# A change to a kernel

A Trainium2 kernel in raw Bass. Each change is traced through the code before it is run; then its result is given, and at the end why.

## The inputs

From the reference program:

~~~python
kernel_name = 'mk_adaln_d2_jaxref_r8_2b1cf7'
~~~

The reference program's inputs, by name, type and shape:

~~~text
L0_attn_query: float32 [4, 1024, 128]
L0_attn_Wq: float32 [128, 128]
L0_attn_bq: float32 [128]
L0_attn_Wk: float32 [128, 128]
L0_attn_bk: float32 [128]
L0_attn_Wv: float32 [128, 128]
L0_attn_bv: float32 [128]
L0_attn_Wo: float32 [128, 128]
L0_attn_bo: float32 [128]
L0_ffn_Wr: float32 [128, 8]
L0_ffn_br: float32 [8]
L0_ffn_W1: float32 [8, 128, 512]
L0_ffn_b1: float32 [8, 512]
L0_ffn_W2: float32 [8, 512, 128]
L0_ffn_b2: float32 [8, 128]
L0_c: float32 [4, 128]
L0_wmod: float32 [128, 768]
L1_attn_Wd_q_w: float32 [128, 64]
L1_attn_Wd_q_b: float32 [64]
L1_attn_Wu_q_w: float32 [64, 128]
L1_attn_Wu_q_b: float32 [128]
L1_attn_Wq_r_w: float32 [64, 128]
L1_attn_Wq_r_b: float32 [128]
L1_attn_Wk_r_w: float32 [128, 128]
L1_attn_Wk_r_b: float32 [128]
L1_attn_Wd_kv_w: float32 [128, 64]
L1_attn_Wd_kv_b: float32 [64]
L1_attn_Wu_k_w: float32 [64, 128]
L1_attn_Wu_k_b: float32 [128]
L1_attn_Wu_v_w: float32 [64, 128]
L1_attn_Wu_v_b: float32 [128]
L1_attn_Wo_w: float32 [128, 128]
L1_attn_Wo_b: float32 [128]
L1_ffn_router_w: float32 [16, 128]
L1_ffn_gate_up_proj: float32 [16, 128, 256]
L1_ffn_down_proj: float32 [16, 128, 128]
L1_ffn_shared_gate_w: float32 [512, 128]
L1_ffn_shared_up_w: float32 [512, 128]
L1_ffn_shared_down_w: float32 [128, 512]
L1_c: float32 [4, 128]
L1_wmod: float32 [128, 768]
~~~

## The kernel

This version passes the check below. Parts that the changes do not touch are left out, as marked.

~~~python
from contextlib import ExitStack
import concourse.bass as bass
import numpy as np
from concourse import mybir
F32, BF16, I32 = mybir.dt.float32, mybir.dt.bfloat16, mybir.dt.int32
ALU = mybir.AluOpType
ACT = mybir.ActivationFunctionType
AX = mybir.AxisListType
P = 128
B, L = 4, 1024
TB = L // P
NT = B * TB
# ... lines 13 to 30 left out
    def __init__(self, eng, sem, base=0):
        self.eng, self.sem, self.base, self.n = eng, sem, base, 0
# ... lines 33 to 61 left out
    def sem(self, name):
        self.sems.append(self.nc.alloc_semaphore(self.prefix + name, next(self.numbers)))
        return self.sems[-1]
def wait_apart(eng, sem, value, least=1):
# ... lines 66 to 71 left out
        body(i, False)
def ends_apart(eng, body):
    body(0, True)
    with eng.Fori(1, B - 1) as b:
        body(b, False)
    body(B - 1, False)
def bounded_gate_on(eng, link, M, tmp, l, g):
    gv, s, a = M.mod[:, l, :, g * P:(g + 1) * P], tmp[:, 0:B, :], tmp[:, B:2 * B, :]
    link(eng.tensor_scalar(s, gv, 0.0, 2.0, ALU.is_ge, ALU.mult))
    link(eng.tensor_scalar(s, s, -1.0, None, ALU.add))
    link(eng.tensor_tensor(a, s, gv, ALU.mult))
    link(eng.tensor_scalar(a, a, 0.25, None, ALU.max))
    link(eng.tensor_tensor(gv, s, a, ALU.mult))
def variance_and_mean(dve, link, M, tiles, var_ready, sign=1.0):
    st, d, v, mean = M.stats[:, tiles, :], M.ln_d[:, tiles], M.ln_v[:, tiles], M.mean[:, tiles]
    link(dve.tensor_tensor(d, st[:, :, 1], st[:, :, 4], ALU.subtract))
    link(dve.scalar_tensor_tensor(out=v, in0=d, scalar=P / 4.0, in1=d, op0=ALU.mult, op1=ALU.mult))
    link(dve.tensor_tensor(v, v, st[:, :, 2], ALU.add))
    link(dve.tensor_tensor(v, v, st[:, :, 5], ALU.add))
    dve.tensor_scalar(v, v, 1.0 / P, LN_EPS, ALU.mult, ALU.add).then_inc(var_ready, 1)
    link(dve.tensor_tensor(mean, st[:, :, 1], st[:, :, 4], ALU.add))
    link(dve.tensor_scalar(mean, mean, 0.5 * sign, None, ALU.mult))
def turn_order():
    order = [("xT", 0, 0), ("xT", 0, 1)]
    for b in range(-1, B + 1):
        if 0 <= b < B:
            order += [("ctxT", b, 0), ("ctxT", b, 1)]
        if 0 <= b - 1:
            order += [("hT", b - 1, 0), ("hT", b - 1, 1)]
        if 0 <= b - 1:
            order.append(("logits", b - 1, 0))
# ... lines 103 to 111 stand in the diff
        stats_ready, rstd_ready, norm1, norm2_dve, norm2_act = (n.sem("stats_ready"), n.sem("rstd_ready"), n.sem("norm1"),
                                                                n.sem("norm2_dve"), n.sem("norm2_act"))
        act_step, nbq_ready, nbq = n.sem("act_step"), n.sem("nbq_ready"), n.sb("nbq", [P, 1])
        t_mm, t_out, var_ready = n.sem("t_mm"), n.sem("t_out"), n.sem("var_ready")
        q_mm, q_act, phiq_ready = n.sem("q_mm"), n.sem("q_act"), n.sem("phiq_ready")
        kv_mm, kv_out, k_act, phik_ready = n.sem("kv_mm"), n.sem("kv_out"), n.sem("k_act"), n.sem("phik_ready")
        s_mm, sm_ready, num_mm, ctx_ready = n.sem("s_mm"), n.sem("sm_ready"), n.sem("num_mm"), n.sem("ctx_ready")
        wog_ready, bog_added, o_mm, x_added, h_ready = n.sem("wog_ready"), n.sem("bog_added"), n.sem("o_mm"), n.sem("x_added"), n.sem("h_ready")
        psT = [n.ps(f"psT{i}", [P, 512]) for i in range(2)]
        psQ = n.ps("psQ", [P, 512])
        psKV = [n.ps(f"psKV{i}", [P, 512]) for i in range(2)]
        psC = [n.ps(f"psC{i}", [P, 512]) for i in range(3)]
        wmod0, cT = n.sb("wmod0", [P, 6 * P]), n.sb("cT", [P, 2, B])
        e, sc, scb0 = n.sb("sig_e", [P, 2, B]), n.sb("silu_c", [P, 2, B]), n.sb("silu_c_bc", [P, B, P])
        tmp = n.sb("tmp", [P, 2 * B, P])
        var_d, nmr = n.sb("var_d", [P, TB]), n.sb("nmr", [P, NT])
        hT, hT2 = n.sb("hT", [P, L]), n.sb("hT2", [P, L])
        eq, rq, phiq = [v[:].rearrange("p c t -> p (c t)").bitcast(F32) for v in M.Q]
        ek, phik = [v[:].rearrange("p c t -> p (c t)").bitcast(F32).rearrange("p (t e) -> p t e", e=P) for v in M.K[:2]]
        kvb = n.sb("kvb", [P, TB, 2 * P + 1])
        NW = P + H
        sm = n.sb("sm", [P, NW])
        groups = ((0, 3), (3, 6), (6, 8))
        NG = len(groups)
        rden = n.sb("rden", [P, TB, H])
        ctx, ctxT = n.sb("ctx", [P, TB, P]), n.sb("ctxT", [P, L])
        wog, bog = n.sb("wog", [P, B, P]), n.sb("bog", [P, B, P])
        half = [slice(0, 4), slice(4, 8)]
        cols = [slice(0, 512), slice(512, 1024)]
        qkv = [(M.ident, D["ident"]), (M.wq0, D["wq0"]), (M.bq0, D["bq0"]), (M.wkv0, D["wkv0"]),
               (M.bkv0, D["bkv0"].partition_broadcast(P))]
# ... lines 143 to 160 left out
        with nc.Block() as block:
            @block.sync
            def _(sp):
# ... lines 164 to 185 left out
            def _(pool):
                link = Link(pool, pool_step)
                def first_rstd(b):
                    pool.wait_ge(var_ready, 1 if b == 0 else 2)
                    pool.tensor_tensor(M.rstd[:, tiles_of(b)], M.ln_v[:, tiles_of(b)], M.half[:, 0:TB], ALU.pow).then_inc(rstd_ready, 1)
                def second_rstd(b):
# ... lines 192 to 202 left out
                        link(pool.tensor_scalar(v, v, 1.0 / P, LN_EPS, ALU.mult, ALU.add))
                    else:
                        pool.wait_ge(var_ready, 3)
                    link(pool.tensor_tensor(r, v, M.half[:, 0:TB], ALU.pow))
                    link(pool.tensor_tensor(nmr[:, tiles_of(b)], mean, r, ALU.mult))
                    pool.tensor_scalar(nmr[:, tiles_of(b)], nmr[:, tiles_of(b)], -1.0, None, ALU.mult).then_inc(rstd_ready, 1)
                for b in range(B):
                    first_rstd(b)
                pool.wait_ge(mod_out, 2 * B)
                bounded_gate_on(pool, link, M, tmp, 0, GA)
                pool.wait_ge(ld_o, 16 * (len(outer) + EARLY_LOADS))
                ga = M.mod[:, 0, :, GA * P:(GA + 1) * P]
                pool.tensor_tensor(wog[:], M.wo0[:].unsqueeze(1).to_broadcast([P, B, P]), ga, ALU.mult).then_inc(wog_ready, 1)
                link(pool.tensor_tensor(bog[:], M.bo0[:].unsqueeze(1).to_broadcast([P, B, P]), ga, ALU.mult))
                def add_bias(b):
                    pool.wait_ge(norm1, 2 * b + 2)
                    xb = M.x[:, tiles_of(b), :]
                    pool.tensor_tensor(xb, xb, bog[:, b, :].unsqueeze(1).to_broadcast([P, TB, P]), ALU.add).then_inc(bog_added, 1)
                for b in range(B - 1):
                    add_bias(b)
                cb = M.mod[:, 0, :, CB * P:(CB + 1) * P]
                pool.tensor_scalar(cb, cb, 1.0, None, ALU.add).then_inc(mod_ready, 1)
                second_rstd(0)
                add_bias(B - 1)
                for b in range(1, B):
                    second_rstd(b)
                last = M.h[:, tiles_of(B - 1), :]
                pool.wait_ge(t_mm, at["hT", B - 1, 1] + 1)
                link(pool.tensor_tensor(last, last, M.mod[:, 0, B - 1, CB * P:(CB + 1) * P].unsqueeze(1).to_broadcast([P, TB, P]), ALU.mult))
                pool.tensor_tensor(last, last, M.mod[:, 0, B - 1, SB * P:(SB + 1) * P].unsqueeze(1).to_broadcast([P, TB, P]),
                                   ALU.add).then_inc(h_ready, 1)
# ... lines 234 to 239 stand in the diff
                    return ins
                def variance(tiles, last):
                    st, d, v, mean = M.stats[:, tiles, :], M.ln_d[:, tiles], M.ln_v[:, tiles], M.mean[:, tiles]
                    link(last)
                    dve.tensor_tensor(mean, st[:, :, 1], st[:, :, 4], ALU.add)
                    link(dve.tensor_tensor(d, st[:, :, 1], st[:, :, 4], ALU.subtract))
                    dve.tensor_scalar(mean, mean, 0.5, None, ALU.mult)
                    link(dve.scalar_tensor_tensor(out=v, in0=d, scalar=P / 4.0, in1=d, op0=ALU.mult, op1=ALU.mult))
                    link(dve.tensor_tensor(v, v, st[:, :, 2], ALU.add))
                    link(dve.tensor_tensor(v, v, st[:, :, 5], ALU.add))
                    dve.tensor_scalar(v, v, 1.0 / P, LN_EPS, ALU.mult, ALU.add).then_inc(var_ready, 1)
                def first_stats(b):
                    dve.wait_ge(ld_x[b], 16)
                    return stats(range(b * TB, (b + 1) * TB))
                def normalise1(b):
                    dve.wait_ge(rstd_ready, b + 1)
                    for t in range(TB):
                        i = b * TB + t
                        ins = dve.tensor_scalar(M.h[:, i, :], M.x[:, i, :], M.mean[:, i:i + 1], M.rstd[:, i:i + 1], ALU.subtract, ALU.mult)
                        if t % 4 == 3:
                            ins.then_inc(norm1, 1)
                def normalise2(b):
                    dve.wait_ge(rstd_ready, B + b + 1)
                    dve.wait_ge(t_mm, at["xT", b, 1] + 1)
                    for t in range(4):
                        i = b * TB + t
                        ins = dve.tensor_scalar(M.h[:, i, :], M.x[:, i, :], M.mean[:, i:i + 1], M.rstd[:, i:i + 1], ALU.subtract, ALU.mult)
                    ins.then_inc(norm2_dve, 1)
                def summary(b):
                    dve.wait_ge(s_mm, b + 1)
                    if b >= 1:
                        dve.wait_ge(num_mm, NG * b)
                    dve.tensor_tensor(sm[:, 0:P], psC[2][:, 0:P], M.blockmask[:], ALU.mult).then_inc(sm_ready, 1)
                    dve.tensor_scalar(sm[:, P:NW], M.headmask[:], psC[2][:, P:P + 1], None, ALU.mult).then_inc(sm_ready, 1)
                def context(b, g):
# ... lines 275 to 278 left out
                    nd = psC[g][:, 0:(t1 - t0) * NW].rearrange("p (t f) -> p t f", f=NW)
# ... lines 280 to 308 left out
                def add_output(b, j):
# ... lines 310 to 312 left out
                    dve.tensor_tensor(xj, xj, psC[j][:].rearrange("p (t f) -> p t f", t=4), ALU.add).then_inc(x_added, 1)
# ... lines 314 to 337 left out
                first_stats(2)
                variance(slice(TB, NT), first_stats(3))
                dve.tensor_copy(M.scb1[:], sc[:, 1, :].unsqueeze(2).to_broadcast([P, B, P]))
                dve.tensor_copy(M.sc1[:], sc[:, 1, :])
                dve.tensor_copy(M.identb[:], M.ident[:])
                for b in range(-1, B + 1):
                    now, ahead = 0 <= b < B, b + 1 < B
                    if now:
                        if b == 0:
                            dve.wait_ge(ld_o, 16 * (len(outer) + EARLY_LOADS))
                        summary(b)
                    if ahead:
                        bias_kv(b + 1, 0)
                        bias_kv(b + 1, 1)
                    if now:
                        for g in range(NG):
                            context(b, g)
                    if ahead:
                        bias_kv(b + 1, 2)
                        bias_kv(b + 1, 3)
                        positive_k(b + 1, 0)
                    if b + 2 < B:
                        normalise1(b + 2)
                    if b >= 1:
                        normalise2(b - 1)
                    if ahead:
                        positive_q(b + 1)
                        positive_k(b + 1, 1)
                    if now:
                        add_output(b, 0)
                        second_stats(b, 0)
# ... lines 369 to 375 stand in the diff
                        modulate(b - 1)
            @block.scalar
            def _(act):
                def turned(kind, b, j):
                    u = at[kind, b, j]
                    act.wait_ge(t_mm, u + 1)
                    return psT[u % 2]
                def turn_hT(b, j):
                    ps = turned("xT", b, j)
                    if b == 0:
                        act.wait_ge(modcol_ready, 1)
                    else:
                        act.wait_ge(kv_mm, 4 * b)
                    act.activation(hT[:, cols[j]], ps[:], ACT.Identity, bias=M.modcol[:, 0, 0, b:b + 1],
                                   scale=M.modcol[:, 0, 1, b:b + 1]).then_inc(t_out, 1)
                def turn_hT2(b, j):
                    ps = turned("hT", b, j)
                    if b >= 1:
                        act.wait_ge(t_mm, at["logits", b - 1, 0] + 1)
                    act.activation(hT2[:, cols[j]], ps[:], ACT.Identity, bias=M.modcol[:, 0, 2, b:b + 1],
                                   scale=M.modcol[:, 0, 3, b:b + 1]).then_inc(t_out, 1)
                def turn_context(b, j):
                    ps = turned("ctxT", b, j)
                    if b >= 1:
                        act.wait_ge(o_mm, 2 * (b - 1) + j + 1)
                    act.activation(ctxT[:, cols[j]], ps[:], ACT.Copy).then_inc(t_out, 1)
                def keep_logits(b):
                    ps = turned("logits", b, 0)
                    act.activation(M.lg0[:, tiles_of(b), :].rearrange("p t e -> p (t e)"), ps[:, 0:TB * E0], ACT.Copy).then_inc(t_out, 1)
                def exponent_q(b, j):
                    act.wait_ge(q_mm, 2 * b + j + 1)
# ... lines 407 to 427 left out
                def modulation(u):
                    b, (c0, c1) = mod_parts(u)
                    act.wait_ge(mod_mm, u + 1)
                    act.activation(M.mod[:, 0, b, c0:c1], psC[u % 3][:, 0:c1 - c0], ACT.Copy).then_inc(mod_out, 1)
# ... lines 432 to 438 left out
                for b in range(-1, B + 1):
                    now, ahead = 0 <= b < B, b + 1 < B
# ... lines 441 to 443 left out
                    if now:
# ... lines 445 to 448 left out
                    if now:
# ... lines 450 to 461 left out
            def _(pe):
                def bank(kind, b, j):
# ... lines 464 to 467 left out
                def turn(kind, b, j):
                    ps = bank(kind, b, j)
# ... lines 470 to 483 left out
                def logits(b):
                    ps = bank("logits", b, 0)
# ... lines 486 to 503 left out
                        t = 2 * q + i
                        mm = pe.matmul(psKV[k % 2][:, i * 256:(i + 1) * 256], hT[:, t * P:(t + 1) * P], M.wkv0[:], start=True, stop=True)
                    mm.then_inc(kv_mm, 1)
                def summary(b):
                    if b == 0:
                        pe.wait_ge(mod_out, 6)
                    else:
                        pe.wait_ge(ctx_ready, NG * b)
                    for t in range(TB):
                        if t % 4 == 0:
                            pe.wait_ge(phik_ready, 2 * b + t // 4 + 1)
                        mm = pe.matmul(psC[2][:, 0:P + 1], phik[:, t, :], kvb[:, t, P:2 * P + 1], start=(t == 0), stop=(t == TB - 1))
                    mm.then_inc(s_mm, 1)
                def numerators(b, g):
                    if g == 0:
                        pe.wait_ge(phiq_ready, b + 1)
                        pe.wait_ge(sm_ready, 2 * b + 2)
                    if g < 2:
                        if b == 0:
                            pe.wait_ge(mod_out, 7 + g)
                        else:
                            pe.wait_ge(x_added, 2 * (b - 1) + g + 1)
                    t0, t1 = groups[g]
                    for t in range(t0, t1):
                        mm = pe.matmul(psC[g][:, (t - t0) * NW:(t - t0 + 1) * NW], phiq[:, t * P:(t + 1) * P], sm[:], start=True, stop=True)
                    mm.then_inc(num_mm, 1)
                def output(b, j):
                    if b == 0 and j == 0:
                        pe.wait_ge(wog_ready, 1)
                    pe.wait_ge(t_out, at["ctxT", b, j] + 1)
                    pe.wait_ge(ctx_ready, NG * b + j + 1)
                    for t in range(4):
# ... lines 536 to 541 stand in the diff
                    mm = pe.matmul(psKV[0][:, i * B:(i + 1) * B], wmod0[:, j * P:(j + 1) * P], sc[:, 0, :], start=True, stop=True)
                mm.then_inc(col_mm, 1)
                pe.wait_ge(sc_ready, 2)
                for u in range(2 * B):
                    b, (c0, c1) = mod_parts(u)
                    if u >= 3:
                        pe.wait_ge(mod_out, u - 2)
                    pe.matmul(psC[u % 3][:, 0:c1 - c0], scb0[:, b, :], wmod0[:, c0:c1], start=True, stop=True).then_inc(mod_mm, 1)
                    if u == TURN_AFTER[0]:
                        pe.wait_ge(ld_qkv, 16 * len(qkv))
                        turn("xT", 0, 0)
                    if u == TURN_AFTER[1]:
                        turn("xT", 0, 1)
                for b in range(-1, B + 1):
                    now, ahead = 0 <= b < B, b + 1 < B
                    if now:
                        summary(b)
                    if ahead:
                        keys(b + 1, 0)
                        keys(b + 1, 1)
                    if now:
                        for g in range(NG):
                            numerators(b, g)
                    if ahead:
                        queries(b + 1, 0)
                        keys(b + 1, 2)
                        keys(b + 1, 3)
                    if now:
                        turn("ctxT", b, 0)
                    if ahead:
# ... lines 572 to 582 stand in the diff
                        logits(b - 1)
                    if b + 2 < B:
                        turn("xT", b + 2, 0)
                        turn("xT", b + 2, 1)
class Dispatch:
    def __init__(self, n, M, E, NS, psR, psN, psI, ohlo, others=0):
        self.others = others
        self.M, self.E, self.NS, self.psR, self.psN, self.psI, self.ohlo = M, E, NS, psR, psN, psI, ohlo
        self.oh_ready, self.cnt_ready, self.tot_mm, self.rank_mm = (n.sem("oh_ready"), n.sem("cnt_ready"),
                                                                    n.sem("tot_mm"), n.sem("rank_mm"))
        self.hi_ready, self.who_ready, self.lo_ready, self.inv_mm = (n.sem("hi_ready"), n.sem("who_ready"),
                                                                     n.sem("lo_ready"), n.sem("inv_mm"))
        self.idx_ready, self.expert_ready, self.slot_ready = n.sem("idx_ready"), n.sem("expert_ready"), n.sem("slot_ready")
        self.t1, self.oh = n.sb("t1", [P, NT, E]), n.sb("oh", [P, NT, E], BF16)
        self.first, self.posf = n.sb("first", [P, NT]), n.sb("posf", [P, NT])
        self.cntp = n.sb("cntp", [P, E], BF16)
        self.cz = [n.sb(f"cz{i}", [P, E // 2 + E]) for i in range(3)]
        self.starts, self.cnti = n.sb("starts", [P, E]), n.sb("cnti", [P, E], I32)
        self.cmp, self.cmps = n.sb("cmp", [1, NS, E]), n.sb("cmps", [1, NS])
        self.hii, self.hif, self.lof = n.sb("hii", [P, NT], I32), n.sb("hif", [P, NT]), n.sb("lof", [P, NT])
        self.ohhi, self.who = n.sb("ohhi", [P, NT, NS], BF16), n.sb("who", [P, NT, 2, NS], BF16)
        if others:
            self.lof_ready, self.apart_ready, self.lo_act = n.sem("lof_ready"), n.sem("apart_ready"), n.sem("lo_act")
            self.nlof = n.sb("nlof", [P, NT])
            self.apart = [n.sb(f"apart{i}", [P, NT // 4, P], BF16) for i in range(2)]
        self.tile_row = n.sb("tile_row", [P, NS])
    def per_tile(self, v):
        return v.unsqueeze(2).to_broadcast([P, NT, self.E])
    def per_expert(self, v, k=NT):
        return v.unsqueeze(1).to_broadcast([v.shape[0], k, self.E])
    def clear(self, dve, link):
        for z in self.cz[:-1]:
# ... lines 615 to 639 left out
    def positions(self, dve, link):
# ... lines 641 to 646 left out
        dve.tensor_copy(self.M.slot[:], self.posf[:]).then_inc(self.slot_ready, 1)
        dve.wait_ge(self.slot_ready, 1)
    def tiles(self, dve, link):
        M, NS = self.M, self.NS
# ... lines 651 to 693 left out
    def ranks(self, pe):
# ... lines 695 to 698 left out
        pe.matmul(self.psN[:, 0:E], self.M.onesb[:], self.cntp[:], start=True, stop=True).then_inc(self.tot_mm, 1)
        for d in range(1, NT):
            mm = pe.matmul(self.psR[:, d * E:NT * E], self.M.onesb[:], flat[:, 0:(NT - d) * E], start=False, stop=(d == NT - 1))
# ... lines 702 to 718 left out
def phase_ffn0(nc, D, M):
    E, NS = E0, NS0
    with Names(nc, "f0_") as n:
# ... lines 722 to 724 left out
        mod_mm, mod_out = n.sem("mod_mm"), n.sem("mod_out")
# ... lines 726 to 731 left out
        banks = [n.ps(f"bank{i}", [P, 512]) for i in range(4)]
        mod_ps = [n.ps(f"mod_ps{i}", [P, 1024]) for i in range(2)]
        psX, ps1 = banks[0:2], banks[2:4]
        psY = [mod_ps[1][:, i * 512:(i + 1) * 512] for i in range(2)]
# ... lines 736 to 744 left out
        disp = Dispatch(n, M, E, NS, banks[0], banks[1], banks[2], ohlo, 2)
        def row_tile(k):
            return M.h[:, k, :] if k < NT else spare[:, k - NT, :]
        with nc.Block() as block:
            @block.sync
            def _(sp):
# ... lines 751 to 771 left out
            def _(pool):
# ... lines 773 to 788 left out
                pool.wait_ge(mod_out, B)
# ... lines 790 to 798 left out
            def _(act):
                def modulated(b):
                    act.wait_ge(mod_mm, b + 1)
                    act.activation(M.mod[:, 1, b, :], mod_ps[b % 2][:, 0:6 * P], ACT.Copy).then_inc(mod_out, 1)
# ... lines 803 to 826 left out
            def _(dve):
# ... lines 828 to 851 left out
                clear_heads(dve, M)
                expert = {}
                for k in range(NS + LAG_Y):
                    if 1 <= k < NS + 1:
                        j = k - 1
                        if j % GT == 0:
                            fetch(nc, M, mybir.EngineType.DVE, expert, j, E)
                        dve.wait_ge(mm1_done, j + 1)
                        if j >= RING:
                            dve.wait_ge(h1T_ready, j - RING + 1)
                        bias = M.b10[:, bass.ds(expert[j], 1), :].rearrange("p o c -> p (o c)").unsqueeze(2).to_broadcast([P, FC0, P])
                        dve.tensor_tensor(h1[j % RING][:], ps1[j % 2][:].rearrange("p (c t) -> p c t", t=P), bias, ALU.add).then_inc(h1_ready, 1)
                    if k >= LAG_Y:
                        j = k - LAG_Y
                        dve.wait_ge(mm2_done, j + 1)
                        if j >= 2 * GT and j % GT == 0:
                            dve.wait_ge(put[j // GT % 2], (j // GT // 2) * 16)
                        dve.tensor_tensor(y[j // GT % 2][:, j % GT, :], psY[j % 2][:, 0:P],
                                          M.b20[:, bass.ds(expert[j], 1), :].rearrange("p o f -> p (o f)"),
                                          ALU.add).then_inc(y_ready, 1)
            @block.tensor
            def _(pe):
                def modulation_of(b):
                    if b >= 2:
                        pe.wait_ge(mod_out, b - 1)
                    for c0, c1 in ((0, 512), (512, 6 * P)):
                        mm = pe.matmul(mod_ps[b % 2][:, c0:c1], M.scb1[:, b, :], M.wmod1[:, c0:c1], start=True, stop=True)
                    mm.then_inc(mod_mm, 1)
                modulation_of(0)
                modulation_of(1)
                for i, j in enumerate((SA, CA, SB, CB)):
# ... lines 883 to 888 stand in the diff
                expert = {}
# ... lines 890 to 895 stand in the diff
                        fetch(nc, M, mybir.EngineType.PE, expert, k, E)
                    if q == 0:
                        pe.wait_ge(first[k], 16)
                        if k >= 2:
                            pe.wait_ge(x0T_ready, k - 1)
                        pe.transpose(psX[k % 2][:, 0:P], row_tile(k), M.ident[:]).then_inc(x0_T, 1)
                    elif k < NS and k % GT == 0:
                        pe.wait_ge(got[q], 16 * GT)
                        if q <= 2:
                            pe.wait_ge(x0T_ready, GT)
                        else:
                            pe.wait_ge(xT_ready, q - 2)
                        for t in range(GT):
                            mm = pe.transpose(psX[q % 2][:, t * P:(t + 1) * P], row_tile(k + t), M.ident[:])
                        mm.then_inc(x_T, 1)
                    if 1 <= k < NS + 1:
                        j = k - 1
                        if j < GT:
                            pe.wait_ge(x0T_ready, j + 1)
                        elif j % GT == 0:
                            pe.wait_ge(xT_ready, j // GT)
                        if j >= 2:
                            pe.wait_ge(h1_ready, j - 1)
                        elif j == 1:
                            pe.wait_ge(modcol_ready, 1)
                        pe.wait_ge(w1_in[j % RING], 16 * (j // RING + 1))
                        for c in range(FC0):
                            mm = pe.matmul(ps1[j % 2][:, c * P:(c + 1) * P], w1[j % RING][:, c * P:(c + 1) * P], xT[j // GT % 2][:, j % GT, :],
                                           start=True, stop=True)
                        mm.then_inc(mm1_done, 1)
                    if k >= LAG_Y:
# ... lines 927 to 934 left out
def fetch(nc, M, kind, expert, j, E):
    _, values = nc.values_load_multi_w_load_instructions(
# ... lines 937 to 963 left out
    M.Q = [n.sb(f"Q{i}", [P, 2, L], BF16) for i in range(NBUF)]
    M.K = [n.sb(f"K{i}", [P, 2, L], BF16) for i in range(NBUF)]
    M.V = [n.sb(f"V{i}", [P, KC, VC + VW], F32) for i in range(NBUF)]
    M.mx = [n.sb(f"mx{i}", [P, QUAD, 4]) for i in range(2)]
    M.mr = n.sb("mr", [P, QUAD * 4])
    M.mp = n.sb("mp", [P, P // (QUAD * 4), QUAD * 4], BF16)
# ... lines 970 to 975 left out
def phase_project_attention1(nc, D, M):
    NM, BORROWED = 2 * B, 3
    with Names(nc, "p1_") as n:
        ld, ld_ones, ones_set = n.sem("ld_rope"), n.sem("ld_ones"), n.sem("ones_set")
        dve_step, pool_step, var_ready, rstd_ready = n.sem("dve_step"), n.sem("pool_step"), n.sem("var_ready"), n.sem("rstd_ready")
# ... lines 981 to 1003 left out
        psT, psC = psA[1][:, 0:512], psA[1][:, 512:1024]
# ... lines 1005 to 1022 left out
        with nc.Block() as block:
            @block.sync
            def _(sp):
# ... lines 1026 to 1069 left out
            def _(pool):
# ... lines 1071 to 1078 left out
                def rstd(c):
                    tiles = slice(4 * c, 4 * c + 4)
                    pool.wait_ge(var_ready, c + 1)
# ... lines 1082 to 1120 left out
            def _(dve):
                link = Link(dve, dve_step)
                def combine(c):
# ... lines 1124 to 1142 left out
                    dve.tensor_scalar(v, v, 1.0 / P, LN_EPS, ALU.mult, ALU.add).then_inc(var_ready, 1)
# ... lines 1144 to 1190 left out
            def _(act):
                def normalise(m):
                    act.wait_ge(rstd_ready, m + 1)
                    if m >= 2:
                        act.wait_ge(xn_T, m - 1)
                    for t in range(4):
                        i = 4 * m + t
                        ins = act.activation(xn[m % 2][:, t, :], M.x[:, i, :], ACT.Identity, bias=nmr[:, i:i + 1], scale=M.rstd[:, i:i + 1])
                    ins.then_inc(xn_ready, 1)
                def modulated(m):
                    act.wait_ge(xn_T, m + 1)
                    if m >= 2:
                        act.wait_ge(k_mm, m - 1)
                    act.activation(hT[m % 2], psT, ACT.Identity, bias=M.modcol[:, 1, 0, m // 2:m // 2 + 1],
                                   scale=M.modcol[:, 1, 1, m // 2:m // 2 + 1]).then_inc(hT_ready, 1)
                def reduced(m):
                    act.wait_ge(ct_mm, m + 1)
                    act.activation(ctT[m % 2], psT, ACT.Identity, bias=M.bcol1[:, 0:1]).then_inc(ct_ready, 1)
                def values(m):
                    act.wait_ge(v_mm, m + 1)
                    if m % 2 == 0 and m >= 4:
                        act.wait_ge(v_stored[m // 2 % 2], 64 * (m // 4))
                    act.activation(vout[m // 2 % 2][:, 4 * (m % 2):4 * (m % 2) + 4, :, 0:HD], psC.rearrange("p (t h d) -> p t h d", t=4, h=H),
                                   ACT.Copy).then_inc(v_out, 1)
                def split(m, qk):
                    j = slice((m % 2) * 512, (m % 2) * 512 + 512)
                    act.wait_ge(full_ready[qk], m + 1)
                    if m % 2 == 0 and m >= 4:
                        act.wait_ge(qk_stored[qk][m // 2 % 2], 16 * STORES[qk] * (m // 4))
                    act.activation(parts[m // 2 % 2][0][:, qk, j], full[:, qk, :], ACT.Copy).then_inc(part1[qk], 1)
                def second(m, qk):
                    j = slice((m % 2) * 512, (m % 2) * 512 + 512)
                    act.wait_ge(rest1[qk], m + 1)
# ... lines 1224 to 1231 stand in the diff
                    values(m)
                    if m + 1 < NM:
                        reduced(m + 1)
                    split(m, 0)
                    second(m, 0)
                    if m + 2 < NM:
                        normalise(m + 2)
                    split(m, 1)
                    second(m, 1)
                def turned(v):
                    k = turn_at(v)
                    act.wait_ge(s_mm, k + 1)
                    if v >= 1:
                        act.wait_ge(m_stored, 16 * v)
                    act.activation(mT[:], psS[k % 3][:].bitcast(BF16)[0:MROWS * QUAD * 4, 0:P], ACT.Copy).then_inc(s_out, 1)
                def evacuate(u):
                    act.wait_ge(pv_done, 2 * KC * (u + 1))
                    if u == BORROWED:
                        for i in range(2):
                            for qk in range(2):
                                act.wait_ge(qk_stored[qk][i], 16 * STORES[qk] * (B // 2))
                            act.wait_ge(v_stored[i], 16 * 4 * (B // 2))
                    act.activation(M.attn[:, u, :], acc[:], ACT.Copy).then_inc(acc_out, 1)
                turned(0)
                for s in range(NSTEPS):
                    if s >= 2:
                        act.wait_ge(pv_done, 2 * (s - 1))
                    for j in range(QUAD):
                        k = score_at(s, j)
                        act.wait_ge(s_mm, k + 1)
                        act.activation(pt[s % 2][:, head_at(s, j), :], psS[k % 3][:], ACT.Exp,
                                       scale=INV_SCALE).then_inc(s_out, 1)
                    if s % KC == 0 and s >= 1:
                        evacuate(s // KC - 1)
                    if s % KC == TURN and s // KC + 1 < NUNITS:
                        turned(s // KC + 1)
                evacuate(NUNITS - 1)
            @block.tensor
            def _(pe):
                def turn(m):
                    pe.wait_ge(xn_ready, m + 1)
                    if m >= 1:
                        pe.wait_ge(ct_ready, m)
                    for t in range(4):
                        mm = pe.transpose(psT[:, t * P:(t + 1) * P], xn[m % 2][:, t, :], M.ident[:])
                    mm.then_inc(xn_T, 1)
                def reduce(m):
                    pe.wait_ge(hT_ready, m + 1)
# ... lines 1280 to 1287 stand in the diff
                    if m >= 1:
                        pe.wait_ge(full_ready[0], m)
                    for k in range(3):
                        mm = pe.matmul(psR[0][k], M.wuq1[:, k * P:(k + 1) * P], ct, start=True, stop=True)
                    mm.then_inc(u_mm, 1)
                    if m + 1 < NM:
                        turn(m + 1)
                    if m >= 1:
                        pe.wait_ge(v_out, m)
                    for t in range(4):
                        mm = pe.matmul(psC[:, t * P:(t + 1) * P], ct[:, t * P:(t + 1) * P], M.wukv1[:, P:2 * P], start=True, stop=True)
                    mm.then_inc(v_mm, 1)
                    if m + 1 < NM:
                        reduce(m + 1)
                    if m >= 1:
                        pe.wait_ge(full_ready[1], m)
                    else:
                        pe.wait_ge(bv_ready, 2)
                    pe.matmul(psR[1][0], M.wukv1[:, 0:P], ct, start=True, stop=True)
                    for k in range(2):
                        mm = pe.matmul(psR[1][1 + k], M.wkr1[:, k * P:(k + 1) * P], h, start=True, stop=True)
                    mm.then_inc(k_mm, 1)
                def a_part(s, t, c):
                    g, w = s // GSTEPS, s % GSTEPS
                    half, pair, qt = w // KC, (w % KC) // 4, w % 4
                    q0, rows = (half * 4 + qt) * P, slice(64 * t, 64 * t + KROWS)
                    if w == 0 and t == 0 and c == 0:
                        pe.wait_ge(group_in[g % NBUF], (g // NBUF + 1) * GROUP_IN)
                    if c == 0 and s == 0 and t == 0:
                        pe.wait_ge(full_ready[0], NM)
                    elif c == 0 and s == 0:
                        pe.wait_ge(ct_ready, NM)
# ... lines 1320 to 1338 left out
                    if k >= 3:
                        pe.wait_ge(s_out, k - 2)
                    pe.matmul(psS[k % 3][:], K[g % NBUF][rows, h // 2, kc * P:(kc + 1) * P],
                              Q[g % NBUF][rows, h // 2, half * 512:(half + 1) * 512],
                              start=True, stop=True).then_inc(s_mm, 1)
                def values(s, part):
                    g, kc = s // GSTEPS, s % KC
                    if part == 0:
                        pe.wait_ge(s_out, score_at(s, QUAD - 1) + 1)
                    if kc == 0 and part == 0 and s >= KC:
                        pe.wait_ge(acc_out, s // KC)
                    cols = slice(part * 256, (part + 1) * 256)
                    for h in range(QUAD):
                        mm = pe.matmul(acc[VW * h:VW * (h + 1), cols], V[g % NBUF][:, kc, h * (HD + 1):h * (HD + 1) + VW],
                                       pt[s % 2][:, h, cols], start=(kc == 0 and part == 0), stop=(kc == KC - 1),
                                       tile_position=(0, VW * h), skip_group_check=True)
                    mm.then_inc(pv_done, 1)
                for s in range(AHEAD):
                    for t in range(2):
                        a_part(s, t, 0)
                        a_part(s, t, 1)
                    if s == KC:
                        pe.wait_ge(full_ready[1], NM)
                        turn(0)
                for s in range(NSTEPS + 1):
                    for t in range(2):
                        for c in range(2):
                            if s + AHEAD < NSTEPS:
                                a_part(s + AHEAD, t, c)
                            if s < NSTEPS:
                                scores(s, 2 * t + c)
                        if t == 1 and s % KC == TURN and s // KC + 1 < NUNITS:
# ... lines 1371 to 1379 stand in the diff
        o_mm, added, wog_ready, pool_step, dve_step = n.sem("o_mm"), n.sem("added"), n.sem("wog_ready"), n.sem("pool_step"), n.sem("dve_step")
        bog_added, stats_ready, rstd_ready = n.sem("bog_added"), n.sem("stats_ready"), n.sem("rstd_ready")
        var_d = n.sb("var_d", [P, TB])
        psN = [n.ps(f"psN{i}", [P, 1024]) for i in range(2)]
        psC = [n.ps(f"psC{i}", [P, 512]) for i in range(2)]
        psO = [n.ps(f"psO{i}", [P, 512]) for i in range(2)]
        NP = NT // 2
        wog, bog = n.sb("wog", [P, B, P]), n.sb("bog", [P, B, P])
        rden = [n.sb(f"rden{i}", [P, 2, H]) for i in range(2)]
        ctx = [n.sb(f"ctx{i}", [P, 2, P]) for i in range(2)]
        ctxT = [n.sb(f"ctxT{i}", [P, 2 * P]) for i in range(2)]
        with nc.Block() as block:
            @block.gpsimd
            def _(pool):
                link = Link(pool, pool_step)
                def rstd(b):
                    tiles = slice(b * TB, (b + 1) * TB)
                    st, v, mean, r = M.stats[:, tiles, :], M.ln_v[:, tiles], M.mean[:, tiles], M.rstd[:, tiles]
                    pool.wait_ge(stats_ready, b + 1)
                    link(pool.tensor_tensor(var_d[:], st[:, :, 1], st[:, :, 4], ALU.subtract))
                    pool.tensor_tensor(mean, st[:, :, 1], st[:, :, 4], ALU.add)
                    link(pool.tensor_tensor(v, var_d[:], var_d[:], ALU.mult))
                    link(pool.tensor_scalar(v, v, P / 4.0, None, ALU.mult))
                    pool.tensor_scalar(mean, mean, -0.5, None, ALU.mult)
                    link(pool.tensor_tensor(v, v, st[:, :, 2], ALU.add))
                    link(pool.tensor_tensor(v, v, st[:, :, 5], ALU.add))
                    link(pool.tensor_scalar(v, v, 1.0 / P, LN_EPS, ALU.mult, ALU.add))
                    link(pool.tensor_tensor(r, v, M.half[:, tiles], ALU.pow))
                    pool.tensor_tensor(M.nmr[:, tiles], mean, r, ALU.mult).then_inc(rstd_ready, 1)
                ga = M.mod[:, 1, :, GA * P:(GA + 1) * P]
                pool.tensor_tensor(wog[:], M.wo1[:].unsqueeze(1).to_broadcast([P, B, P]), ga, ALU.mult).then_inc(wog_ready, 1)
                link(pool.tensor_tensor(bog[:], M.bo1[:].unsqueeze(1).to_broadcast([P, B, P]), ga, ALU.mult))
# ... lines 1412 to 1417 left out
            def _(pe):
                for k in range(NP + 2):
# ... lines 1420 to 1440 left out
                    if 1 <= k <= NP:
# ... lines 1442 to 1445 left out
                        for t in range(2):
                            mm = pe.transpose(psC[j % 2][:, t * P:(t + 1) * P], ctx[j % 2][:, t, :], M.ident[:])
                        mm.then_inc(ctx_T, 1)
                        if j == NP - 1:
                            keep_clock(pe, M, psN[0], 6)
                keep_clock(pe, M, psN[0], 20)
            @block.scalar
            def _(act):
# ... lines 1454 to 1456 left out
                for j in range(NP):
# ... lines 1458 to 1460 left out
                    act.activation(ctxT[j % 2][:], psC[j % 2][:, 0:2 * P], ACT.Copy).then_inc(ctxT_ready, 1)
# ... lines 1462 to 1465 left out
            def _(dve):
# ... lines 1467 to 1499 left out
        self.M, self.banks = M, banks
# ... lines 1501 to 1514 left out
        M, c, f = self.M, k // FCS, k % FCS
# ... lines 1516 to 1560 left out
        M = self.M
# ... lines 1562 to 1569 left out
def phase_ffn1(nc, D, M):
    E, NS, NC = E1, NS1, 2 * B
    with Names(nc, "f1_") as n:
        var_ready, rstd_ready = n.sem("var_ready"), n.sem("rstd_ready")
# ... lines 1574 to 1586 left out
        banks = [n.ps(f"bank{i}", [P, 512]) for i in range(8)]
# ... lines 1588 to 1591 left out
        disp = Dispatch(n, M, E, NS, banks[0], banks[1], banks[2], [big[:, q * 8:(q + 1) * 8, :] for q in range(4)])
# ... lines 1593 to 1605 left out
        with nc.Block() as block:
            @block.sync
            def _(sp):
# ... lines 1609 to 1630 left out
            def _(pool):
                link = Link(pool, pool_step)
                pool.wait_ge(var_ready, 1)
# ... lines 1634 to 1669 left out
            def _(act):
# ... lines 1671 to 1720 left out
            def _(dve):
                link = Link(dve, dve_step)
                variance_and_mean(dve, link, M, slice(NT - TB, NT), var_ready, -1.0)
# ... lines 1724 to 1816 left out
            def _(pe):
# ... lines 1818 to 1839 left out
                keep_clock(pe, M, banks[7], 8)
                turn(1)
                logits(0)
                keep_clock(pe, M, banks[7], 8)
                turn(2)
                logits(1)
                keep_clock(pe, M, banks[7], 8)
                turn(3)
                logits(2)
                keep_clock(pe, M, banks[7], 8)
# ... lines 1850 to 1935 left out
def declare(nc, M):
    M.x = M.sb("x", [P, NT, P])
    M.stats = M.sb("stats", [P, NT, 6])
    M.ln_d, M.ln_v = M.sb("ln_d", [P, NT]), M.sb("ln_v", [P, NT])
    M.mean, M.rstd, M.half = M.sb("mean", [P, NT]), M.sb("rstd", [P, NT]), M.sb("half", [P, NT])
    M.mod = M.sb("mod", [P, 2, B, 6 * P])
    M.modcol = M.sb("modcol", [P, 2, 4, B])
    M.trib, M.onesb, M.laneb = M.sb("trib", [P, P], BF16), M.sb("onesb", [P, P], BF16), M.sb("laneb", [P, P], BF16)
    M.nmr = M.sb("nmr_l1", [P, NT])
    M.gate, M.zeros = M.sb("gate", [P, NT]), M.sb("zeros", [P, P])
    M.slot, M.expert = M.sb("slot", [P, NT], I32), M.sb("expert", [1, NS1], I32)
    M.result1 = nc.dram_tensor("result1", [NS1 * P, P], F32).ap()
    M.hrows0 = nc.dram_tensor("hrows0", [NT * P, P], F32).ap()
    M.result0 = nc.dram_tensor("result0", [NS0 * P, P], F32).ap()
    M.gidx = M.sb("gidx", [P, NS1], I32)
    M.lane, M.pcol, M.ip1 = M.sb("lane", [P, P]), M.sb("pcol", [P, 1]), M.sb("ip1", [P, NT])
    M.h_stored = M.sem("h_stored")
    M.qk_rows = [nc.dram_tensor(f"{x}_rows", [B * H, KROWS, L], BF16).ap() for x in "qk"]
    M.v_rows = nc.dram_tensor("v_rows", [NGRP, P, KC, VC], F32).ap()
    M.m_rows = nc.dram_tensor("m_rows", [2, MROWS * QUAD * 4, P], BF16).ap()
    M.ident, M.identb = M.sb("ident", [P, P]), M.sb("identb", [P, P], BF16)
    M.wq0, M.wkv0, M.wo0 = M.sb("wq0", [P, P]), M.sb("wkv0", [P, 2 * P]), M.sb("wo0", [P, P])
    M.bq0, M.bkv0, M.bo0 = M.sb("bq0", [P, 1]), M.sb("bkv0", [P, 2 * P]), M.sb("bo0", [P, P])
    M.blockmask, M.headmask = M.sb("blockmask", [P, P]), M.sb("headmask", [P, H])
    M.tri = M.sb("tri", [P, P])
    M.idents, M.tiles = M.sb("idents", [P, E1]), M.sb("tiles", [P, NS1])
    M.wr0, M.br0 = M.sb("wr0", [P, E0]), M.sb("br0", [P, E0])
    M.wd1, M.wuq1, M.wukv1, M.wkr1 = (M.sb("wd1", [P, 2 * DR]), M.sb("wuq1", [P, 3 * P]),
                                      M.sb("wukv1", [P, 2 * P]), M.sb("wkr1", [P, 2 * P]))
    M.bcol1 = M.sb("bcol1", [P, 8])
    M.wo1, M.bo1 = M.sb("wo1", [P, P]), M.sb("bo1", [P, P])
    M.wr1 = M.sb("wr1", [P, E1])
def declare_experts0(M, n):
    M.w20 = n.sb("w20", [P, E0, FC0, P])
    M.b10, M.b20 = n.sb("b10", [P, E0, FC0]), n.sb("b20", [P, E0, P])
def declare_experts1(M, n):
    M.wgu1, M.wdn1 = n.sb("wgu1", [P, E1, 2 * F1]), n.sb("wdn1", [P, E1, P])
    M.wsg1, M.wsd1 = n.sb("wsg1", [P, 2 * FS]), n.sb("wsd1", [P, FCS, P])
# ... lines 1974 to 2032 left out
~~~

## The check

Each version is built for the chip and then run in the instruction-level simulator with its race detector on. The run must end, and the outputs must be finite and agree with the reference within bounds. A version can fail by a data race, a semaphore race, a deadlock, NaN or inf, wrong values, a read of memory that it has not written, or a refusal by the build. The simulator fills memory that was never written with NaN and refuses most reads of bytes that still belong to an earlier tile.

## Change 1, to the kernel above

~~~diff
--- before.py
+++ after.py
@@ -103,9 +103,13 @@
         if b + 2 < B:
             order += [("xT", b + 2, 0), ("xT", b + 2, 1)]
     return {use: u for u, use in enumerate(order)}
+def keep_clock(pe, M, bank, n):
+    for _ in range(n):
+        pe.matmul(bank[:, 0:P], M.onesb[:], M.onesb[:], start=True, stop=True)
 def phase_front(nc, D, M):
     at = turn_order()
     with Names(nc, "fr_") as n:
+        ones_there = n.sem("ones_there")
         ld_c, ld_x, ld_qkv, ld_o, ld_later = n.sem("ld_c"), [n.sem(f"ld_x{b}") for b in range(B)], n.sem("ld_qkv"), n.sem("ld_o"), n.sem("ld_later")
         sig_exp, dve_step, pool_step, sc_ready = n.sem("sig_exp"), n.sem("dve_step"), n.sem("pool_step"), n.sem("sc_ready")
         col_mm, modcol_ready, mod_mm, mod_out, mod_ready = n.sem("col_mm"), n.sem("modcol_ready"), n.sem("mod_mm"), n.sem("mod_out"), n.sem("mod_ready")
@@ -234,6 +238,7 @@
             @block.vector
             def _(dve):
                 link = Link(dve, dve_step)
+                dve.memset(M.onesb[:], 1.0).then_inc(ones_there, 1)
                 def stats(tiles):
                     for i in tiles:
                         ins = dve.bn_stats(M.stats[:, i, :], M.x[:, i, :])
@@ -369,7 +374,6 @@
                         add_output(b, 1)
                         second_stats(b, 1)
                     if b == B:
-                        dve.memset(M.onesb[:], 1.0)
                         dve.tensor_copy(M.trib[:], M.tri[:])
                         dve.tensor_copy(M.laneb[:], M.lane[:])
                     if 1 <= b < B:
@@ -536,6 +540,7 @@
                         i = 4 * j + t
                         mm = pe.matmul(psC[j][:, t * P:(t + 1) * P], ctxT[:, i * P:(i + 1) * P], wog[:, b, :], start=True, stop=True)
                     mm.then_inc(o_mm, 1)
+                pe.wait_ge(ones_there, 1)
                 pe.wait_ge(ld_c, 32)
                 pe.wait_ge(sc_ready, 1)
                 for i, j in enumerate((SA, CA, SB, CB)):
@@ -572,11 +577,14 @@
                         queries(b + 1, 1)
                     if now:
                         turn("ctxT", b, 1)
+                        keep_clock(pe, M, psC[2], 14)
                         output(b, 0)
                         output(b, 1)
                     if b >= 1:
+                        keep_clock(pe, M, psC[2], 8 if now else 36)
                         turn("hT", b - 1, 0)
                         turn("hT", b - 1, 1)
+                        keep_clock(pe, M, psC[2], 12)
                     if b >= 1:
                         if b == 1:
                             pe.wait_ge(ld_o, 16 * (len(outer) + EARLY_LOADS))
@@ -883,6 +891,9 @@
                     mm = pe.matmul(banks[3][:, i * B:(i + 1) * B], M.wmod1[:, j * P:(j + 1) * P], M.sc1[:], start=True, stop=True)
                 mm.then_inc(col_mm, 1)
                 disp.ranks(pe)
+                pe.wait_ge(mod_out, 1)
+                pe.wait_ge(disp.slot_ready, 1)
+                keep_clock(pe, M, mod_ps[0], 52)
                 disp.inverse(pe)
                 modulation_of(2)
                 modulation_of(3)
@@ -890,6 +901,7 @@
                 pe.wait_ge(disp.expert_ready, 1)
                 pe.wait_ge(disp.idx_ready, 1)
                 pe.wait_ge(mod_out, B)
+                keep_clock(pe, M, mod_ps[0], 16)
                 for k in range(NS + LAG_Y):
                     q = k // GT
                     if k < NS and k % GT == 0:
@@ -1224,8 +1236,8 @@
                     act.activation(parts[m // 2 % 2][1][:, qk, j], rest[:, qk, :], ACT.Copy).then_inc(part2[qk], 1)
                 normalise(0)
                 modulated(0)
+                reduced(0)
                 normalise(1)
-                reduced(0)
                 for m in range(NM):
                     if m + 1 < NM:
                         modulated(m + 1)
@@ -1280,8 +1292,12 @@
                     pe.matmul(psT, M.wd1[:], hT[m % 2], start=True, stop=True).then_inc(ct_mm, 1)
                 pe.wait_ge(bv_ready, 1)
                 pe.matmul(psR[1][0][:, 0:P], bvs[:], M.wo1[:], start=True, stop=True).then_inc(bias_mm, 1)
+                pe.wait_ge(var_ready, 1)
+                keep_clock(pe, M, psC, 48)
                 turn(0)
+                keep_clock(pe, M, psC, 12)
                 reduce(0)
+                keep_clock(pe, M, psC, 10)
                 for m in range(NM):
                     ct, h = ctT[m % 2], hT[m % 2]
                     pe.wait_ge(ct_ready, m + 1)
@@ -1371,9 +1387,6 @@
                             turn(s // KC + 1)
                         if s >= 1:
                             values(s - 1, t)
-def keep_clock(pe, M, bank, n):
-    for _ in range(n):
-        pe.matmul(bank[:, 0:P], M.onesb[:], M.onesb[:], start=True, stop=True)
 def phase_output1(nc, D, M):
     with Names(nc, "o1_") as n:
         num_T, ctx_ready, ctx_T, ctxT_ready = n.sem("num_T"), n.sem("ctx_ready"), n.sem("ctx_T"), n.sem("ctxT_ready")
~~~

### Trace

1. Hunks in order.
- `keep_clock` moves ahead of `phase_front`; body unchanged: n matmuls into `bank[:, 0:P]` from `M.onesb`.
- `phase_front` gains semaphore `ones_there`.
- The vector block starts with `dve.memset(M.onesb[:], 1.0).then_inc(ones_there, 1)`; the memset at `b == B` goes.
- The front's PE waits `ones_there` before `ld_c`.
- PE writes `psC[2][:, 0:P]` 14 times after `turn("ctxT", b, 1)`, 8 or 36 times before `turn("hT", b - 1, 0)`, and 12 times after the hT turns.
- `phase_ffn0`: waits `mod_out` 1 and `slot_ready` 1, then 52 writes to `mod_ps[0]`; 16 more after `mod_out` B.
- `phase_project_attention1`, scalar: `reduced(0)` now precedes `normalise(1)`.
- Same phase, PE: waits `var_ready` 1, then 48, 12 and 10 writes to `psC`.
- The old definition of `keep_clock` goes.

2. Operand legality. `M.onesb` is `[P, P]` BF16, used as stationary and moving. The output is 128 fp32 columns, 512 bytes in one 2 KiB bank. In the front `bank` is a `[P, 512]` tensor; in ffn0 a `[P, 1024]` tensor whose first 128 columns are taken; in p1 the view `psA[1][:, 512:1024]`, starting at byte 2048 of that tensor. Each output stays in one bank. The definition at module level is seen by all phases.

3. Who writes `M.onesb` before the first read? The DVE memset is the first instruction of its block and depends on nothing. PE executes `pe.wait_ge(ones_there, 1)` before any matmul, so every front `keep_clock` is behind it. The tensor is declared with `M.sb` in `declare`, and `phase_output1` already reads it through `keep_clock`, so it outlives p1. The removed memset carried no increment, so no wait loses its partner. `ones_there` has one increment and one wait. The front's printed names come to about 44 semaphores, against the 256 on the core, of which some are reserved.

4. Front, first use of `psC[2]`. Modulation parts u = 2 and u = 5 go to `psC[u % 3]`, bank 2, and ACT reads them. `summary(0)` waits `mod_out` 6, so both reads are over. At b = 0 PE summary writes `psC[2][:, 0:P+1]`. DVE reads it in two instructions, each incrementing `sm_ready`, and `numerators(0, 0)` waits `sm_ready` 2. Then g = 2 writes tiles 6 and 7 there, and DVE `context(0, 2)` reads them.

5. Can the 14 new matmuls hit bank 2 while `context(b, 2)` still reads? The waits in `turn` are left out. `output(b, 1)` waits `ctx_ready` only to `NG * b + 2`, one short of group 2, and now stands after the new writes, so it closes nothing. But `turn("ctxT", b, 1)` transposes token tiles 4 to 7, which ACT then copies to `cols[1]`, 512 to 1024. Tiles 6 and 7 are products of `groups[2] = (6, 8)`. The transposes therefore need the result of `context(b, 2)`, which is computed from `psC[2]`. Any wait making that `ctx` data visible also follows the PSUM reads that made it. The starting version has this data dependence and passes, so the wait is there; the semaphore's name is unseen. PE completes matmuls in program order, and the new writes come after the turn.

6. Middle trip b = 1, `now` true. After the outputs in `psC[0]` and `psC[1]`, 8 matmuls go to bank 2, then hT turns in `psT`, then 12 more. Does a reader of `psC[2]` wake in that span? The DVE's next one is `summary(2)`, gated by `s_mm` 3, which PE increments only later. `add_output` reads `psC[j]` with j of 0 and 1. ACT reads `psT`, `psQ` or `psKV` in what is printed. No collision follows.

7. Is a live value lost? `summary(b+1)` opens with `start=(t == 0)` and rewrites columns 0 to P, and numerators use `start=True`. No accumulation group is open in bank 2 when `keep_clock` runs. Last trip b = 4: `now` is false, 36 then 12 writes; `context(3, 2)` was waited out in trip 3 and no further summary exists.

8. ffn0, first wait. `modulation_of(0)` writes `mod_ps[0]`, and ACT's `modulated(0)` reads it and increments `mod_out` to 1. PE waits that 1, so the 52 matmuls follow the read. `modulation_of(1)` lives in `mod_ps[1]`, other banks. Afterwards `modulation_of(2)` rewrites both ranges with `start=True`. Ranks accumulate in `banks[0]`, untouched.

9. Can `slot_ready` deadlock? Its increment ends `positions`, on the slot copy, which needs ranks; PE issued `disp.ranks(pe)` before the wait. Inverse consumes the later high/low one-hots. `dve.wait_ge(self.slot_ready, 1)` ends `positions`, so DVE itself passes that point before `tiles`. For `mod_out` 1, ACT must reach `modulated(0)`, whose `mod_mm` 1 is already issued. ACT's order in 803 to 826 is left out; a cycle would need `modulated(0)` behind something PE produces only in inverse or later, and nothing printed puts it there.

10. The 16 matmuls in ffn0 come after `pe.wait_ge(mod_out, B)`: `modulated(2)`, the last reader of `mod_ps[0]`, has finished. Later `psY` is cut from `mod_ps[1]` only, and `psX`, `ps1` from `banks`. No conflict there.

11. p1, ACT reorder. ACT: `normalise(0)` gives `xn_ready` 1; `modulated(0)` waits `xn_T` 1 from `turn(0)` and gives `hT_ready` 1; `reduced(0)` waits `ct_mm` 1 from `reduce(0)`, which waits only for `hT_ready` 1 as printed. It then gives `ct_ready` 1. `normalise(1)` gives `xn_ready` 2. PE at m = 0 waits `ct_ready` 1, does the u matmuls and calls `turn(1)`, needing `xn_ready` 2 and `ct_ready` 1. Neither `turn(0)` nor `reduce(0)` needs `xn_ready` 2, so there is no cycle. `xn[1]` is a separate buffer, and `rstd_ready` counts keep their meaning.

12. p1, `var_ready`. DVE's `combine(c)` increments it; pool waits `c + 1`, PE waits 1. PE stands there after `bias_mm`, so DVE work needing `bias_mm` is free to go on. `combine(0)` would have to need `turn(0)` or later to block, yet `turn(0)` itself depends on `xn_ready`, hence on rstd and `var_ready` 1. The new wait therefore repeats a dependency PE already had.

13. p1, `psC`. The first reader is ACT `values(0)`, gated by `v_mm` 1, incremented after the 4 v matmuls that rewrite all 512 columns with `start=True`. All 70 new writes precede them on PE. `psT` is the other half of `psA[1]`, columns 0 to 511, a different 2 KiB bank, so ACT reading `psT` in `modulated(0)` beside the 12 writes, or in `reduced(0)` beside the 10, does not collide. Is `psR[1][0]` or another view laid over `psC`? Those lines are left out; the m loop has `psR[0]`, `psR[1]`, `psT` and `psC` live together, six banks plus two, which fills the eight without overlap.

14. Weighing: no printed line yields a race, cycle or unwritten read. The riskiest new access is the 14-fold write of `psC[2]` after `turn("ctxT", b, 1)`, against `context(b, 2)`; it is closed by the transposes of tiles 6 and 7 that `groups` assigns to that group. Some doubt remains for the unseen ACT order in ffn0. The forecast is a pass.

Verdict before the run: it passes the check (chance of passing: 90 in 100).

### Result

The version passed the check. It also gave the right result on a Trainium2 chip.

## Why change 1 passed

A near version read memory that it had not written, or went out of bounds:

~~~text
RuntimeError: Attempt to read data for sbuf tensor onesb (id: 16) accessed memory that's uninitialized
~~~

From that version to this one:

~~~diff
--- before.py
+++ after.py
@@ -110,4 +110,5 @@
     at = turn_order()
     with Names(nc, "fr_") as n:
+        ones_there = n.sem("ones_there")
         ld_c, ld_x, ld_qkv, ld_o, ld_later = n.sem("ld_c"), [n.sem(f"ld_x{b}") for b in range(B)], n.sem("ld_qkv"), n.sem("ld_o"), n.sem("ld_later")
         sig_exp, dve_step, pool_step, sc_ready = n.sem("sig_exp"), n.sem("dve_step"), n.sem("pool_step"), n.sem("sc_ready")
@@ -238,4 +239,5 @@
             def _(dve):
                 link = Link(dve, dve_step)
+                dve.memset(M.onesb[:], 1.0).then_inc(ones_there, 1)
                 def stats(tiles):
                     for i in tiles:
@@ -373,5 +375,4 @@
                         second_stats(b, 1)
                     if b == B:
-                        dve.memset(M.onesb[:], 1.0)
                         dve.tensor_copy(M.trib[:], M.tri[:])
                         dve.tensor_copy(M.laneb[:], M.lane[:])
@@ -540,4 +541,5 @@
                         mm = pe.matmul(psC[j][:, t * P:(t + 1) * P], ctxT[:, i * P:(i + 1) * P], wog[:, b, :], start=True, stop=True)
                     mm.then_inc(o_mm, 1)
+                pe.wait_ge(ones_there, 1)
                 pe.wait_ge(ld_c, 32)
                 pe.wait_ge(sc_ready, 1)
~~~

The easiest place to break is the source of the dummy matmuls: `keep_clock` reads `M.onesb` on PE as both stationary and moving operand. Its first call in `phase_front` comes in trip b = 0, after `turn("ctxT", b, 1)`. Without the moved lines, the only printed write of `M.onesb` in that phase is `dve.memset(M.onesb[:], 1.0)` under `if b == B`, trip 4 of DVE's loop. DVE's trip 4 lies far behind PE's trip 0, and no wait held PE's reads back until that memset.

The near version had exactly that order. Its message names the tensor, `sbuf tensor onesb`, as uninitialized. It names no instruction; the reader is likely PE's first `keep_clock` matmul.

In this version the memset is the first DVE instruction, depends on nothing and carries `.then_inc(ones_there, 1)`. PE executes `pe.wait_ge(ones_there, 1)` before its first matmul, and every `keep_clock` in the front comes later in PE's stream. The memset removed at `b == B` carried no increment, so no wait lost its partner.

The rule comes from the message and the stated check: bytes must be written before they are read. That a wait is needed between DVE and PE comes from the Trainium skill's "The Big Picture" page: engines run in parallel and order only through semaphores. The near version on a chip: not run.

The trace in hindsight. The forecast was right. Step 3 decided it: it asked who writes `M.onesb` before the first read and closed that with the memset as the first instruction of the DVE block and `pe.wait_ge(ones_there, 1)`; the near version has neither the early memset nor this wait. One sentence of step 6 is false as worded: the printed ACT code reads `psT` and, in `modulation`, `psC[u % 3]`, while no printed ACT line reads `psQ` or `psKV`. Its conclusion for ACT's printed reads stands, because `summary(0)` waits `mod_out` 6, so the modulation reads of bank 2 (u = 2 and 5) are over before the first `keep_clock`. Recounts agree: 44 semaphores with `ones_there`, 48 + 12 + 10 = 70 matmuls into `psC` before the v matmuls.

Step 5 rested on left-out waits in `turn` and `context`, partly by "passes, so the wait is there". Step 9 left ACT's order open, and step 13 inferred the PSUM layout. The passing run settles the deadlock doubt and shows no detected race for these in the simulator. The right result on the chip stands as its own evidence, but it does not show which hidden line orders the `psC[2]` accesses.

To carry over. When a change makes an engine read a constant tile earlier than before, find that tile's first write and check that a wait or a barrier puts it before the first new read, even if the values computed are thrown away.
